# A change to a kernel

A Trainium2 kernel in raw Bass. Each change is traced through the code before it is run; then its result is given, and at the end why.

## The inputs

The reference program's inputs, by name, type and shape:

~~~text
x: float32 [6250, 256]
src: int32 [106250]
dst: int32 [106250]
edge_attr_16: float32 [106250, 16]
edge_attr_4: float32 [106250, 4]
edge_attr_64: float32 [106250, 64]
L0_gnn_W_up0: float32 [64, 64]
L0_gnn_W_up1: float32 [64, 64]
L0_gnn_M1: float32 [16, 64]
L0_gnn_M2: float32 [64, 64]
L0_gnn_M3: float32 [64, 64]
L0_gnn_M4: float32 [64, 256]
L0_gnn_W_lin0: float32 [64, 64]
L0_gnn_W_lin1: float32 [64, 64]
L0_gnn_Wsc0: float32 [64, 64]
L0_gnn_Wsc1: float32 [64, 64]
L0_gnn_Wc0: float32 [64, 5]
L0_gnn_Wc1: float32 [64, 4]
L0_gnn_WB0: float32 [64, 64]
L0_gnn_WB1: float32 [64, 64]
L0_gnn_gamma0: float32 [64]
L0_gnn_beta0: float32 [64]
L0_gnn_gamma1: float32 [64]
L1_gnn_W_src: float32 [256, 256]
L1_gnn_gamma: float32 [256]
L1_gnn_beta: float32 [256]
L2_gnn_W: float32 [256, 256]
L2_gnn_W_e: float32 [64, 256]
L2_gnn_att_src: float32 [8, 32]
L2_gnn_att_dst: float32 [8, 32]
L2_gnn_att_edge: float32 [8, 32]
L2_gnn_bias: float32 [256]
L2_gnn_gamma: float32 [256]
L2_gnn_beta: float32 [256]
L3_gnn_W: float32 [256, 256]
L3_gnn_att_src: float32 [8, 32]
L3_gnn_att_dst: float32 [8, 32]
L3_gnn_bias: float32 [256]
L3_gnn_gamma: float32 [256]
L3_gnn_beta: float32 [256]
~~~

## The kernel

This version passes the check below. Parts that the changes do not touch are left out, as marked.

~~~python
from contextlib import ExitStack
import numpy as np
import concourse.bass as bass
from concourse import mybir
F32 = mybir.dt.float32
BF16 = mybir.dt.bfloat16
I32 = mybir.dt.int32
ALU = mybir.AluOpType
ACT = mybir.ActivationFunctionType
AX = mybir.AxisListType
DVE = mybir.EngineType.DVE
PE = mybir.EngineType.PE
ds = bass.ds
P = 128
N, E, D = 6250, 106250, 256
NT = 49
# ... lines 17 to 21 left out
ST = ET + NT
Z = 7
SP_ = Z * P
C = 64
H, CH = 8, 32
HW = CH + 1
TW = H * HW
G = 7
NG = NT // G
FAR = 1.0e6
PAD = 1 << 20
LOW = -1.0e38
EPS = 1e-5
U = 16
NB = ST // U
U2 = 8
# ... lines 38 to 44 stand in the diff
HD = 2 * HQ * (U + 1) + P + 1
KP = U + 16
class Count:
    def __init__(self, sem):
        self.sem, self.base, self.n = sem, 0, 0
    def inc(self, ins, by=1):
        ins.then_inc(self.sem, by)
        self.n += by
        return ins
    def value(self):
        return self.base + self.n
    def set(self, base):
        self.base, self.n = base, 0
def scope(nc, sems, gathers=()):
    es = ExitStack()
    got = {s: es.enter_context(nc.semaphore(s)) for s in sems}
# ... lines 61 to 107 left out
def later(i):
    return not isinstance(i, int) or i > 0
def known(eng, value):
    return value if isinstance(value, int) else eng.lower_val(value)
def reach(eng, sem, value):
    if not isinstance(value, int) or value > 0:
# ... lines 114 to 116 left out
def tiles(ap):
    return ap.rearrange("(t p) f -> p t f", p=P)
def wide(t):
    return t.rearrange("p a d -> p (a d)")
class Projection:
    names = ["w", "fold", "st", "ag", "ep", "sq", "rc", "h", "tr", "ht", "mm", "o", "st0", "st1", "kp", "sum", "sc"]
    def __init__(self, nc, k, tag, s, es, outputs, width, split=False, att=None, self_score=False):
        self.nc, self.k, self.outputs, self.split, self.att, self.self_score = nc, k, outputs, split, att, self_score
        self.S = {n: s[tag + n] for n in self.names}
# ... lines 126 to 151 left out
    def moments(self, v, t):
        nc, S, b = self.nc, self.S, t % 2
        for g in range(G):
            ins = nc.vector.bn_stats(self.raw[:, g, :], self.k.x[:, t * G + g, :])
        ins.then_inc(S["st"], 1)
        v.wait_ge(S["st"], t + 1)
# ... lines 158 to 166 left out
        nc, S, k, at = self.nc, self.S, self.k, slice(t * G, (t + 1) * G)
# ... lines 168 to 172 left out
    def work(self, a, n):
        nc, S, k = self.nc, self.S, self.k
# ... lines 175 to 177 left out
        sc, sh = k.rstd[:, n:n + 1], k.shift[:, n:n + 1]
        if self.split:
            nc.scalar.activation(hv[:, 0:C], xv[:, 0:C], ACT.Relu, bias=sh, scale=sc)
            nc.scalar.activation(hv[:, C:D].rearrange("p (x c) -> p x c", x=3),
                                 xv[:, C:D].rearrange("p (c x) -> p x c", x=3), ACT.Relu, bias=sh, scale=sc
                                 ).then_inc(S["h"], 1)
        else:
            nc.scalar.activation(hv, xv, ACT.Relu, bias=sh, scale=sc).then_inc(S["h"], 1)
# ... lines 186 to 195 left out
        to, of = self.hT[:, n % 2, :, :].rearrange("p q c -> p (q c)"), self.psT[:, n % 2, 0:2 * P]
# ... lines 197 to 213 left out
        nc, S, t = self.nc, self.S, n // G
# ... lines 215 to 227 left out
    def store(self, eng, t):
        eng.wait_ge(self.S["o"], (t + 1) * G)
        for table, off, wd in self.outputs:
            eng.dma_start(tiles(table[t * G * P:(t + 1) * G * P, :]), self.o[:, t % 2, :, off:off + wd]
# ... lines 232 to 236 left out
        nc, S, w = self.nc, self.S, self.w
# ... lines 238 to 253 left out
                                   ).then_inc(self.S["kp"], 1)
    def scores(self, v):
        nc, k, c, rest = self.nc, self.k, Count(self.S["sc"]), self.rest
        def step(ins):
            c.inc(ins)
            v.wait_ge(c.sem, c.value())
        v.wait_ge(self.S["kp"], NG)
        a_dst = self.kept[:, :, 0:H]
        step(nc.vector.tensor_copy(k.recv[:, :, 0:H], a_dst))
        step(nc.vector.tensor_tensor(rest[:, 0], a_dst, k.recv[:, :, 0:H], ALU.subtract))
        step(nc.vector.tensor_copy(k.recv[:, :, H:2 * H], rest[:, 0]))
        step(nc.vector.tensor_tensor(rest[:, 1], rest[:, 0], k.recv[:, :, H:2 * H], ALU.subtract))
        step(nc.vector.tensor_copy(k.recv[:, :, 2 * H:3 * H], rest[:, 1]))
        if self.self_score:
            step(nc.vector.tensor_tensor(rest[:, 0], a_dst, self.kept[:, :, H:2 * H], ALU.add))
            step(nc.vector.scalar_tensor_tensor(out=k.own[:, :, :], in0=rest[:, 0], scalar=0.2, in1=rest[:, 0],
# ... lines 270 to 276 stand in the diff
    with es:
        S = {n: s["prep_" + n] for n in names + soft}
        def sb(name, shape, dt=F32):
            return es.enter_context(nc.sbuf_tensor("prep_" + name, shape, dt))
        dstn = sb("dstn", [83, 10, P], I32)
        lastf = sb("lastf", [83, 10])
        zero = sb("zero", [1, P])
        pad = sb("pad", [1, P], I32)
        neg = sb("neg", [1, 1], I32)
        thri = sb("thri", [P, NT], I32)
        thr = sb("thr", [P, NT])
        onei = sb("onei", [P, NT], I32)
        ones1 = sb("ones1", [P, NT])
        svi = sb("svi", [P, Z], I32)
        sv = sb("sv", [P, Z])
        ioti = sb("ioti", [P, P], I32)
# ... lines 293 to 312 left out
        run = sb("run", [P, 2, Z, P])
# ... lines 314 to 323 left out
        ct = sb("ct", [NB, 1])
        heads = sb("heads", [NB, HD])
        usew = sb("usew", [NB, P])
        whole = sb("whole", [P, Z], I32)
# ... lines 328 to 335 left out
        def _(sp):
# ... lines 337 to 339 left out
            for off in (0, 2):
                if off:
                    sp.wait_ge(S["pa"], 32)
                for lo, hi in ((1, 817), (817, FT)):
                    e0 = lo * P - 1 + off
                    sp.dma_start(k.dst_tab[lo:hi, off:off + P], k.dst[e0:e0 + (hi - lo) * P].rearrange("(t p) -> t p", p=P)
                                 ).then_inc(S["pd" if off else "pa"], 16)
# ... lines 347 to 355 left out
            for t_, ap in zip(tail, (k.rbf, k.sh)):
                sp.dma_start(t_[:, :], ap[FT * P:E, :].rearrange("e f -> (e f)").partition_broadcast(P)).then_inc(S["tl"], 16)
            sp.wait_ge(S["sc"], 2)
            sp.dma_start(k.dst_rows.rearrange("(m q) p -> q m p", q=P), relb[:, :, :]).then_inc(S["st"], 16)
# ... lines 360 to 362 left out
            sp.dma_start(row[:, :], k.meta[0:1]).then_inc(S["ml"], 16)
            sp.dma_start(nextp[:, 0:Z - 1], k.meta[1, 1:1 + (Z - 1) * P].rearrange("(m q) -> q m", q=P),
                         allow_slow_non_contiguous=True).then_inc(S["nx"], 16)
            sp.dma_start(nextp[0:P - 1, Z - 1:Z], k.meta[1, (Z - 1) * P + 1:SP_].rearrange("(m q) -> q m", q=P - 1),
                         allow_slow_non_contiguous=True).then_inc(S["nx"], 16)
            for a in range(3):
                sp.dma_start(by[:, a, :], k.meta[1 + a, 0:ST].rearrange("(b u) -> b u", u=U)).then_inc(S["hd"], 16)
            sp.dma_start(lastp[1:NB, :], k.meta[2, 0:ST].rearrange("(b u) -> b u", u=U)[0:NB - 1, U - 1:U],
                         allow_slow_non_contiguous=True).then_inc(S["hd"], 16)
            sp.wait_ge(S["sl"], 6)
            sp.dma_start(k.lines.rearrange("(m q) f -> q m f", q=P), lines[:, :, :]).then_inc(S["st"], 16)
# ... lines 374 to 376 left out
            for a in (3, 4):
                sp.dma_start(by[:, a, :], k.meta[1 + a, 0:ST].rearrange("(b u) -> b u", u=U)).then_inc(S["hd"], 16)
            sp.wait_ge(S["cv"], 4)
            sp.dma_start(k.heads, heads[:, :]).then_inc(S["st"], 16)
            sp.wait_ge(S["st"], 16 * 3)
            pj.stored(sp)
        @block.gpsimd
        def _(g):
# ... lines 385 to 405 left out
            for m in range(Z):
                at = bass.IndirectOffsetOnAxis(ap=ti[:, m:m + 1], axis=0)
                g.indirect_dma_start(dsti[:, m, :], None, k.dst_tab, at).then_inc(S["gd"], 16)
            for m in range(Z):
                at = bass.IndirectOffsetOnAxis(ap=ti[:, m:m + 1], axis=0)
                g.indirect_dma_start(srci[:, m, :], None, k.src_tab, at).then_inc(S["gr"], 16)
            def put(m):
                b = m % 3
                g.wait_ge(S[f"g{b}"], 32 * (m // 3 + 1))
                if m == Z - 1:
                    g.wait_ge(S["fx"], 2)
                g.dma_start(k.rbf_steps[m * P:(m + 1) * P, :], extra[b][:, :]).then_inc(S[f"e{b}"], 16)
                g.dma_start(k.sh_steps[m * P:(m + 1) * P, :], extrs[b][:, :]).then_inc(S[f"e{b}"], 16)
            for m in range(Z):
                b = m % 3
                at = bass.IndirectOffsetOnAxis(ap=whole[:, m:m + 1], axis=0)
                if m >= 3:
                    g.wait_ge(S[f"e{b}"], 32 * (m // 3))
                if m >= 2:
                    g.wait_ge(pj.S["o"], (m - 1) * G)
                for to, ap in ((extra, k.rbf), (extrs, k.sh)):
                    g.indirect_dma_start(to[b][:, :], None, ap[0:FT * P, :].rearrange("(t p) f -> t (p f)", p=P), at
                                         ).then_inc(S[f"g{b}"], 16)
                if m >= 1:
                    put(m - 1)
            put(Z - 1)
            for b in range(3):
# ... lines 433 to 439 stand in the diff
            pj.load(a, load_weights)
            pj.root(a, 0)
            pj.root(a, 1)
            for n in range(NT + 2):
                if n < NT:
                    pj.work(a, n)
                if n >= 2:
                    pj.evacuate(a, n - 2)
                    if (n - 2) % G == G - 1:
                        pj.store(a, (n - 2) // G)
                if n % G == 3 and 2 <= n // G + 1 < NG:
                    pj.root(a, n // G + 1)
        @block.tensor
        def _(pe):
            def turned():
                pe.wait_ge(S["gs"], 1)
                for m in range(Z):
                    nc.tensor.transpose(ps[m // 4][:, m % 4 * P:(m % 4 + 1) * P], srcf[:, m, :], k.ident[:, :])
                pe.wait_ge(S["sc"], 1)
                for m in range(Z):
                    nc.tensor.transpose(ps[2 + m // 4][:, m % 4 * P:(m % 4 + 1) * P], rel[:, m, :], k.ident[:, :])
                pe.wait_ge(S["mt"], 1)
                nc.tensor.transpose(ps[1][0:4 * Z, 3 * P:4 * P], meta[:, :, :].rearrange("p a m -> p (a m)"),
                                    k.ident[:, :]).then_inc(S["tr"], 1)
            def turned2():
                pe.wait_ge(S["mt"], 2)
                nc.tensor.transpose(ps[0][0:2 * Z, 0:P], meta2[:, :, :].rearrange("p a m -> p (a m)"), k.ident[:, :]
                                    ).then_inc(S["tr"], 1)
            def turned3():
                pe.wait_ge(S["ct"], 2)
                nc.tensor.transpose(ps[2][0:1, 0:NB], ct[:, :], k.ident[0:NB, 0:NB])
                nc.tensor.transpose(ps[2][:, 64:64 + NB], usew[:, :], k.ident[0:NB, 0:NB]).then_inc(S["tr"], 1)
            pe.wait_ge(S["pool"], 10)
# ... lines 473 to 485 stand in the diff
                    turned3()
        @block.vector
        def _(v):
            c = Count(S["v"])
            def step(ins):
                c.inc(ins)
                v.wait_ge(c.sem, c.value())
            def each(t, n, m):
                return t.unsqueeze(n).broadcast_to(m)
            def project(n0, n1):
                for n in range(n0, n1):
# ... lines 497 to 503 stand in the diff
            v.wait_ge(S["pool"], 9)
            c.inc(nc.vector.tensor_copy(thr[:, :], thri[:, :]))
            c.inc(nc.vector.tensor_copy(ones1[:, :], onei[:, :]))
            c.inc(nc.vector.tensor_copy(sv[:, :], svi[:, :]))
            c.inc(nc.vector.tensor_copy(k.iota[:, :], ioti[:, :]))
            c.inc(nc.vector.tensor_copy(k.lane[:, :], pi[:, :]))
            v.wait_ge(S["ld"], 32)
            step(nc.vector.tensor_copy(lastf[:, :], dstn[:, :, P - 1]))
            step(nc.vector.tensor_tensor(cmp[:, :, :], each(lastf[:, :], 1, [83, NT, 10]),
                                         each(thr[0:83, :], 2, [83, NT, 10]), ALU.is_lt))
            nc.vector.tensor_reduce(cnt[:, :], cmp[:, :, :], AX.X, ALU.add).then_inc(S["cnt"], 1)
            v.wait_ge(S["c"], 1)
            step(nc.vector.tensor_tensor(pos[:, :], ps[0][:, 0:NT], ones1[:, :], ALU.add))
            step(nc.vector.tensor_tensor(big[:, :, :], each(sv[:, :], 2, [P, Z, NT]), each(pos[:, :], 1, [P, Z, NT]),
                                         ALU.is_gt))
            step(nc.vector.tensor_reduce(xs[:, :], big[:, :, :], AX.X, ALU.add))
            step(nc.vector.tensor_tensor(big[:, :, :], each(sv[:, :], 2, [P, Z, NT]), each(pos[:, :], 1, [P, Z, NT]),
                                         ALU.is_equal))
            step(nc.vector.tensor_reduce(ise[:, :], big[:, :, :], AX.X, ALU.add))
            step(nc.vector.tensor_tensor(tf[:, :], sv[:, :], xs[:, :], ALU.subtract))
            step(nc.vector.tensor_tensor(tf[:, :], tf[:, :], ise[:, :], ALU.subtract))
            nc.vector.tensor_scalar(whole[:, :], tf[:, :], float(FT - 1), None, ALU.min)
# ... lines 526 to 535 stand in the diff
                                         each(thr[:, 1:NT], 1, [P, Z, NT - 1]), ALU.is_ge))
            step(nc.vector.tensor_reduce(jm[:, :], big[:, :, 1:NT], AX.X, ALU.add))
            step(nc.vector.scalar_tensor_tensor(out=use[:, :], in0=xs[:, :], scalar=float(P), in1=dstf[:, :, 1],
                                                op0=ALU.mult, op1=ALU.is_le))
            step(nc.vector.tensor_tensor(use[:, :], use[:, :], ise[:, :], ALU.mult))
            step(nc.vector.tensor_tensor(base[:, :], xs[:, :], jm[:, :], ALU.subtract))
            step(nc.vector.tensor_tensor(base[:, :], base[:, :], ise[:, :], ALU.mult))
            step(nc.vector.tensor_tensor(jm[:, :], base[:, :], jm[:, :], ALU.add))
            step(nc.vector.tensor_scalar(base[:, :], jm[:, :], float(P), None, ALU.mult))
            step(nc.vector.scalar_tensor_tensor(out=base[:, :], in0=use[:, :], scalar=FAR, in1=base[:, :],
                                                op0=ALU.mult, op1=ALU.add))
            nc.vector.tensor_tensor(rel[:, :, :], dstf[:, :, 1:P + 1], each(base[:, :], 2, [P, Z, P]), ALU.subtract
                                    ).then_inc(S["sc"], 1)
            v.wait_ge(S["sc"], 1)
            nc.vector.tensor_copy(relb[:, :, :], rel[:, :, :]).then_inc(S["sc"], 1)
            v.wait_ge(S["gr"], 16 * Z)
            nc.vector.tensor_copy(srcf[:, :, :], srci[:, :, :]).then_inc(S["gs"], 1)
            step(nc.vector.tensor_tensor(npen[:, :, 0:P], dstf[:, :, 1:P + 1], dstf[:, :, 0:P], ALU.not_equal))
            step(nc.vector.tensor_scalar(base[:, :], use[:, :], LOW, -LOW, ALU.mult, ALU.add))
            step(nc.vector.tensor_tensor(npen[:, :, 0:P], npen[:, :, 0:P], each(base[:, :], 2, [P, Z, P]), ALU.mult))
            c.inc(nc.vector.tensor_copy(meta[:, 0, :], jm[:, :]))
            c.inc(nc.vector.tensor_scalar(meta[:, 1, :], npen[:, :, 0], -1.0, None, ALU.mult))
            c.inc(nc.vector.tensor_copy(meta[:, 2, :], dstf[:, :, P]))
            step(nc.vector.tensor_scalar(meta[:, 3, :], use[:, :], LOW, None, ALU.mult))
            v.sem_inc(S["mt"], 1)
            v.wait_ge(S["tr"], 1)
            nc.vector.tensor_copy(metaT[:, :], ps[1][0:4 * Z, 3 * P:4 * P]).then_inc(S["me"], 1)
            c.inc(nc.vector.tensor_copy(k.src_of[:, 0:4 * P], ps[0][:, 0:4 * P]))
# ... lines 564 to 570 stand in the diff
            step(nc.vector.tensor_scalar(npen[:, :, P], nextp[:, :], -1.0, None, ALU.mult))
            for m in range(Z):
                c.inc(nc.vector.tensor_tensor_scan(run[:, 0, m, :], none[:, :], npen[:, m, 0:P], 0.0, ALU.add, ALU.max))
                c.inc(nc.vector.tensor_tensor_scan(run[:, 1, m, :][:, ::-1], none[:, :], npen[:, m, 1:P + 1][:, ::-1], 0.0,
                                                   ALU.add, ALU.max))
                project(SECOND + m, SECOND + m + 1)
            v.wait_ge(c.sem, c.value())
            nc.vector.tensor_scalar(lines[:, :, 0:P + 1], npen[:, :, :], -1.0, None, ALU.mult).then_inc(S["sl"], 1)
            project(SECOND + Z, SECOND + Z + 1)
            for a in range(2):
                nc.vector.tensor_scalar(lines[:, :, P + 1 + a * P:P + 1 + (a + 1) * P], run[:, a, :, :], -1.0, None,
                                        ALU.mult).then_inc(S["sl"], 1)
                project(SECOND + Z + 1 + a, SECOND + Z + 2 + a)
            nc.vector.tensor_scalar(meta2[:, 0, :], run[:, 0, :, P - 1], -1.0, None, ALU.mult).then_inc(S["sl"], 1)
            nc.vector.tensor_scalar(meta2[:, 1, :], run[:, 1, :, 0], -1.0, None, ALU.mult).then_inc(S["sl"], 1)
            nc.vector.tensor_tensor(lines[:, :, 3 * P + 1:LW], dstf[:, :, 1:P + 1], dstf[:, :, 2:P + 2], ALU.not_equal
                                    ).then_inc(S["sl"], 1)
            project(SECOND + Z + 3, SECOND + Z + 4)
            v.wait_ge(S["sl"], 6)
# ... lines 590 to 592 left out
            project(FOURTH, THIRD)
            K = U + 1
            nc.vector.memset(heads[:, 0:2 * HQ * K], LOW).then_inc(S["ct"], 1)
            v.wait_ge(S["hd"], 16 * 6)
            v.wait_ge(S["ct"], 1)
            for a in range(2):
                rows_ = heads[:, a * HQ * K:(a + 1) * HQ * K].rearrange("b (h u) -> b h u", u=K)
                nc.vector.tensor_copy(rows_[:, :, 1 - a:K - a], each(by[:, 3 + a, :], 1, [NB, HQ, U])).then_inc(S["cv"], 1)
            step(nc.vector.tensor_tensor(big2[:, 1:NT], lastp[:, :].broadcast_to([NB, NT - 1]), thr[0:NB, 1:NT], ALU.is_ge))
            step(nc.vector.tensor_reduce(ct[:, :], big2[:, 1:NT], AX.X, ALU.add))
            step(nc.vector.scalar_tensor_tensor(out=lastp[:, :], in0=ct[:, :], scalar=-float(P), in1=lastp[:, :],
                                                op0=ALU.mult, op1=ALU.add))
            nc.vector.tensor_scalar(heads[:, 2 * HQ * K:2 * HQ * K + P], k.iota[0:NB, :], lastp[:, 0:1], None,
                                    ALU.is_equal).then_inc(S["cv"], 1)
            nc.vector.tensor_scalar(heads[:, HD - 1:HD], by[:, 0, 0:1], -1.0, None, ALU.is_ge).then_inc(S["cv"], 1)
            step(nc.vector.tensor_copy(usew[:, :].rearrange("b (h u) -> b h u", u=U), each(by[:, 2, :], 1, [NB, H, U])))
            v.sem_inc(S["ct"], 1)
            v.wait_ge(S["tr"], 3)
            nt = k.node_of[:, :].rearrange("o (b u) -> o b u", u=KP)
            c.inc(nc.vector.tensor_copy(nt[:, :, 0:U], row[:, 0:ST].rearrange("o (b u) -> o b u", u=U)))
# ... lines 613 to 619 stand in the diff
                last = to[(Z - 1) % 3][:, 0:n]
# ... lines 621 to 626 stand in the diff
        pj = Projection(nc, k, tag, s, es, outputs, width, att=att, self_score=self_score)
        S = pj.S
        block = es.enter_context(nc.Block())
        @block.sync
        def _(sp):
            pj.load(sp, load_weights)
            for t in range(NG):
                pj.store(sp, t)
            pj.stored(sp)
        @block.scalar
        def _(a):
            pj.root(a, 0)
            for n in range(NT + 2):
                if n < NT:
                    pj.work(a, n)
                if n >= 2:
# ... lines 643 to 674 left out
def aggregate(nc, k, tag, w_e, att_edge):
# ... lines 676 to 678 left out
    with es:
        S = {n: s[tag + n] for n in names + ["gat0", "gat1", "gat2", "gat3"]}
# ... lines 681 to 685 left out
        Q = U2 // 2
        HALF = W // 2
        NF = (ET + EU - 1) // EU
        idx = [sb(f"idx{b}", [P, U2], I32) for b in range(4)]
        rows = [sb(f"rows{b}", [P, U2, W]) for b in range(4)]
        sel = [sb(f"sel{b}", [P, U2, P]) for b in range(4)]
# ... lines 692 to 703 left out
        i_sem, r_sem = [S[f"idx{b}"] for b in range(4)], [S[f"gat{b}"] for b in range(4)]
        per = 16 * U2
        AGE = 4
        def eras(eng, body):
            for t in range(AGE):
                body(t, t, 0, True)
            with eng.Fori(1, (NF - 1) // AGE) as i:
                for c in range(AGE):
                    body(i * AGE + c, c, i, True)
            for t in range((NF - 1) // AGE * AGE, NB2):
                body(t, t % AGE, t // AGE, t < NF)
        def turns(c, i):
            return i * (AGE // 4) + c // 4
        @block.sync
        def _(sp):
            for o in (0, 1):
                sp.dma_start(we[o * C:(o + 1) * C, :], w_e).then_inc(S["w"], 16)
            sp.dma_start(av[:, :], att_edge.rearrange("h c -> (h c)").partition_broadcast(P)).then_inc(S["w"], 16)
            def load(t, c, i, left):
# ... lines 723 to 729 stand in the diff
                    sp.dma_start(f[b][:, :, :], tiles(k.attr[ds(t * (EU * P), EU * P), :])).then_inc(f_sem[b], 16)
                elif left:
                    whole = FT - t * EU
                    sp.dma_start(f[b][:, 0:whole, :], tiles(k.attr[t * EU * P:FT * P, :])).then_inc(f_sem[b], 16)
                    sp.dma_start(f[b][0:LE, whole, :], k.attr[FT * P:E, :]).then_inc(f_sem[b], 16)
            eras(sp, load)
        @block.gpsimd
# ... lines 737 to 750 stand in the diff
        def _(pe):
            def turn(t, b, n):
                pe.wait_ge(f_sem[b], n * 16 + (32 if isinstance(t, int) and t == NF - 1 else 16))
                reach(pe, S["fe"], t)
                for j in range(EU // 2):
                    nc.tensor.transpose(psF[:, j * P:(j + 1) * P],
                                        f[b][:, 2 * j:2 * j + 2, :].rearrange("p u f -> p (u f)"), k.ident[:, :])
            def attribute(t, b):
                pe.wait_ge(S["fe"], t + 1)
                reach(pe, S["ev"], t)
                return nc.tensor.matmul(psS[:, :], V[:, :], fT[:, b, :], start=True, stop=True)
            def sums(t, b, half):
                reach(pe, S["acc"], t * U2 + Q * (half - 1))
                to = psA[:, half]
                for n in range(Q):
# ... lines 766 to 773 left out
            def multiply(t, c, i, left):
# ... lines 775 to 781 left out
                if not isinstance(t, int) or 1 <= t <= NF:
# ... lines 783 to 788 left out
        def _(a):
# ... lines 790 to 793 left out
            def result(t, b, n):
                a.wait_ge(S["hb"], t + 2)
                if later(n):
# ... lines 797 to 800 left out
                a.dma_start(k.edge_tab[ds(t * EU, EU), :].rearrange("(n r) (h e) -> (r h) n e", r=2, h=H),
                            res[:, b, :, :]).then_inc(e_sem[b], 16)
            def one_hot(t, b):
                reach(a, S["hb"], t - 3)
                for u in range(U2):
                    ins = nc.scalar.activation(sel[b][:, u, :], k.iota[:, :], ACT.Abs, bias=k.dst_in[:, ds(t * U2 + u, 1)],
# ... lines 807 to 811 left out
            def body(t, c, i, left):
                if left:
                    leave(t, c % 4, turns(c, i))
                if not (isinstance(t, int) and t >= NB2 - 2):
                    one_hot(t + 2, (c + 2) % 4)
                if not isinstance(t, int) or 1 <= t <= NF:
# ... lines 818 to 824 left out
        def _(v):
# ... lines 826 to 838 left out
            def add(t, c, i, left):
                _, at = nc.values_load_multi_w_load_instructions(
                    k.node_tile[0:1, ds(t * U2, U2)], engines=[DVE], min_val=0, max_val=NT - 1,
                    skip_runtime_bounds_check_because="made in prepare() from counts of at most NT - 1")
                for half in range(2):
                    v.wait_ge(S["hb" if half else "ha"], t + 1)
                    of = psA[:, half]
                    for n in range(Q):
                        u = half * Q + n
                        ready = known(v, t * U2 + u)
                        to = wide(k.acc[:, ds(at[u], 1), :])
# ... lines 850 to 854 left out
                        if u == 0 and isinstance(t, int) and t == 0:
# ... lines 856 to 863 left out
def convolve(nc, k, tag):
# ... lines 865 to 868 left out
    QB = UC // 2
    EC = QB * P
    with es:
        S = {n: s[tag + n] for n in names + gats}
# ... lines 873 to 876 left out
        idx = [sb(f"idx{b}", [P, UC], I32) for b in range(2)]
        rbf = [sb(f"rbf{b}", [P, UC, 16]) for b in range(2)]
        sh = [sb(f"sh{b}", [P, UC, 4]) for b in range(2)]
        rows = [sb(f"rows{b}", [P, 2, 4, D]) for b in range(2)]
        sel = [sb(f"sel{b}", [P, UC, P]) for b in range(2)]
# ... lines 882 to 896 left out
        i_sem = [S["idx0"], S["idx1"]]
        g_sem = [[S["gat00"], S["gat01"]], [S["gat10"], S["gat11"]]]
        lr_sem, ls_sem = [S["lr0"], S["lr1"]], [S["ls0"], S["ls1"]]
        def batches(eng, body):
            for t in range(2):
                body(t, t % 2, t // 2)
            with eng.Fori(1, NBC // 2 - 3) as i:
                for b in range(2):
                    body(i * 2 + b, b, i)
            for t in range(NBC - 6, NBC):
                body(t, t % 2, t // 2)
        def is_one(t):
            return not isinstance(t, int) or t < NBC
        def place(n):
            return n % 2 * 2 + n // 2
        def rbf_load(eng, t, b):
            eng.dma_start(rbf[b][:, :, :], k.rbf_steps[ds(t * UC, UC), :].rearrange("t (e f) -> e t f", f=16)
# ... lines 914 to 922 stand in the diff
            def load(t, b, i):
                if later(i):
                    for m in range(2):
                        sp.wait_ge(g_sem[b][m], i * 64)
                    sp.dma_start(idx[b][:, :], k.src_of[:, ds(t * UC, UC)]).then_inc(i_sem[b], 16)
                if later(i):
                    sp.wait_ge(S["sk"], (t - 1) * 2)
                sp.dma_start(sh[b][:, :, :], k.sh_steps[ds(t * UC, UC), :].rearrange("t (e f) -> e t f", f=4)
                             ).then_inc(ls_sem[b], 16)
            pairs(sp, NBC, load)
        @block.gpsimd
        def _(g):
# ... lines 935 to 941 stand in the diff
                        g.wait_ge(S["tp"], t * 2 + (m - 1))
# ... lines 943 to 949 stand in the diff
        def _(a):
            def stage(q, t, b):
                n, free = (("rt", "m1"), ("m1", "m2"), ("m2", "m3"), ("m3", None))[q]
                a.wait_ge(S[n], t + 1)
                if free is not None:
                    reach(a, S[free], t - 1)
                else:
                    reach(a, S["tp"], (t - 1) * 2)
                to = (rT, r1, r2, r3)[q][b]
                nc.scalar.activation(to[:, :], psM[:, b, 0:P] if q == 0 else psM[:, b, :],
                                     ACT.Copy if q == 0 else ACT.Silu).then_inc(S[("rx", "a1", "a2", "a3")[q]], 1)
            def spread(t, b, i, m):
                if m == 0:
                    a.wait_ge(ls_sem[b], i * 16 + 16)
                a.wait_ge(g_sem[b][m], i * 64 + 64)
# ... lines 965 to 984 left out
            for t in range(2):
                stage(0, t, t)
                rbf_load(a, t + 2, t)
# ... lines 988 to 991 left out
            rbf_load(a, 4, 0)
# ... lines 993 to 995 left out
            def body(t, b, i):
# ... lines 997 to 999 left out
                if is_one(t + 3):
                    stage(0, t + 3, 1 - b)
                    if is_one(t + 5):
                        rbf_load(a, t + 5, 1 - b)
# ... lines 1004 to 1014 left out
        def _(pe):
            pe.wait_ge(S["w"], 16 * (UC + 6))
# ... lines 1017 to 1043 left out
            def multiply(t, b, m):
                pe.wait_ge(S["msg"], t * 2 + (m + 1))
                pe.wait_ge(S["sel"], t + 1)
                for q in range(2):
                    reach(pe, S["acc"], t * UC + (4 * m + 2 * q - 2))
# ... lines 1049 to 1086 left out
        def _(v):
            nc.vector.memset(k.acc[:, :, 0:D], 0.0).then_inc(S["cl"], 1)
            v.wait_ge(S["w"], 16 * (UC + 6))
            inv3 = float(1.0 / np.sqrt(np.float32(3.0)))
            nc.vector.tensor_scalar(m4[:, 3 * C:], m4[:, 3 * C:], inv3, None, ALU.mult).then_inc(S["wf"], 1)
            def select(t, b, i):
                reach(v, S["mm"], (t - 1) * 4)
                nc.vector.tensor_tensor(sel[b][:, :, :], k.iota[:, :].unsqueeze(1).broadcast_to([P, UC, P]),
                                        k.dst_in[:, ds(t * UC, UC)].unsqueeze(2).broadcast_to([P, UC, P]),
# ... lines 1096 to 1119 left out
            def tiles_of(at, n):
                return nc.values_load_multi_w_load_instructions(
                    k.node_tile[0:1, ds(at, n)], engines=[DVE], min_val=0, max_val=NT - 1,
                    skip_runtime_bounds_check_because="made in prepare() from counts of at most NT - 1")[1]
            def add(t, m, at):
                for q in range(2):
                    v.wait_ge(S["mm"], t * 4 + (2 * m + q + 1))
                    for u in range(2):
                        ready = known(v, t * UC + (4 * m + 2 * q + u))
                        to = wide(k.acc[:, ds(at[2 * q + u], 1), 0:D])
                        ins = nc.vector.tensor_tensor(to, to, psA[:, q, u, :], ALU.add)
                        if isinstance(t, int) and t + m + q + u == 0:
# ... lines 1132 to 1136 left out
            def body(t, b, i):
                first = isinstance(t, int) and t == 0
                products(t, b, i, 0)
                at = [None] * 4 + list(tiles_of(0, 4)) if first else list(tiles_of(t * UC - 4, UC))
                if not first:
# ... lines 1142 to 1149 left out
def contract(nc, k, tag):
    names = ["w", "skip0", "skip1", "tr", "at", "lin", "a", "sq", "c", "b", "out", "o", "vs", "pt", "pq"]
    es, s = scope(nc, [tag + n for n in names])
    with es:
        S = {n: s[tag + n] for n in names}
# ... lines 1155 to 1187 left out
        def _(sp):
# ... lines 1189 to 1192 left out
            for g in range(NQ):
                reach(sp, S["o"], 2 * (g - 1))
                n = min(8, NT - 8 * g)
                sp.dma_start(skip[g % 2][:, 0:n, :], tiles(k.skip[8 * g * P:(8 * g + n) * P, :])
# ... lines 1197 to 1347 left out
def batch_norm(nc, k, tag, gammas, betas, vectors, ptag, load_weights, outputs, att=None):
# ... lines 1349 to 1352 left out
    with es:
        S = {n: s[tag + n] for n in names}
# ... lines 1355 to 1401 left out
        else:
            @block.gpsimd
            def _(g):
                for m in range(Z):
                    b = m % 2
                    reach(g, S[f"e{b}"], 16 * (m // 2))
                    g.indirect_dma_start(score[b][:, :], None, k.edge_tab,
                                         bass.IndirectOffsetOnAxis(ap=k.tile_of[:, m:m + 1], axis=0)
# ... lines 1410 to 1441 left out
        def _(pe):
            def total(t, b, i, more):
                pe.wait_ge(S["y"], t + 1)
                first = t == 0
                for g in range(G):
                    n = LN if t * G + g == NT - 1 else P
                    ins = nc.tensor.matmul(ps[:, 0, 0:D], k.ones[0:n, :], row(t * G + g)[0:n, :], start=first and g == 0,
# ... lines 1449 to 1459 left out
            def total2(t, b, i, more):
                pe.wait_ge(S["sq"], t + 1)
                first = t == 0
                for g in range(G):
                    n = LN if t * G + g == NT - 1 else P
                    ins = nc.tensor.matmul(ps[:, 1, 0:wd], k.ones[0:n, :], sq[0:n, b, g, 0:wd], start=first and g == 0,
# ... lines 1466 to 1553 left out
def gat(nc, k, tag, edge, own):
# ... lines 1555 to 1558 left out
    with es:
        S = {n: s[tag + n] for n in names + ["ga0", "ga1", "ga2"]}
        RW = TW + (H if own else 0)
        K = U + 1
        HU = H * U
# ... lines 1564 to 1569 left out
        idx = [sb(f"idx{b}", [P, U], I32) for b in range(3)]
# ... lines 1571 to 1574 left out
        hd = [sb(f"hd{b}", [P, HD]) for b in range(3)]
# ... lines 1576 to 1580 left out
        sc = sb("sc", [HU, P])
# ... lines 1582 to 1588 left out
        of = sb("of", [P, HQ, K])
# ... lines 1590 to 1602 left out
        ix, lns, hds, aes, gas = ([S[n + str(b)] for b in range(3)] for n in ("ix", "ln", "hd", "ae", "ga"))
        quarter = [(S["q0"], 1), (S["q1"], 1), (S["q2"], 1), (S["dt"], 2)]
        scores, turned, others, factor = slice(3 * P, 4 * P), slice(0, P), slice(P, 2 * P), slice(3 * P, 3 * P + H)
# ... lines 1606 to 1612 left out
        def _(sp):
            def indices(t, b, i):
                if later(i):
                    sp.wait_ge(gas[b], i * full)
                sp.dma_start(idx[b][:, :], k.src_of[:, ds(t * U, U)]).then_inc(ix[b], 16)
            def load(t, b, i):
                if not (isinstance(t, int) and t == NB - 1):
                    indices(t + 1, (b + 1) % 3, i + (b + 1) // 3)
                reach(sp, S["oh"], t)
                sp.dma_start(bc[:, :], k.dst_rows[ds(t * U, U)].rearrange("t e -> (t e)").partition_broadcast(P)
                             ).then_inc(S["bc"], 16)
                if later(i):
                    sp.wait_ge(S["d"], t - 2)
                sp.dma_start(ln[b][:, 0:LU], k.lines[ds(t * U, U), 0:LU].unsqueeze(0).broadcast_to([H, U, LU])
                             ).then_inc(lns[b], 16)
                if edge:
                    sp.dma_start(ae[b][:, :], k.edge_steps[ds(t * U, U), :].rearrange("u (h e) -> h u e", h=H)
                                 ).then_inc(aes[b], 16)
# ... lines 1631 to 1649 stand in the diff
        def _(pe):
            def tiles_of(t):
                return nc.values_load_multi_w_load_instructions(
                    k.node_of[0:1, ds(t * KP, U)], engines=[PE], min_val=0, max_val=NT - 1,
                    skip_runtime_bounds_check_because="made in prepare() from counts of at most NT - 1")[1]
            def spread(t, at):
                pe.wait_ge(S["oh"], t + 1)
                reach(pe, S["z"], t)
                for u in range(U):
                    ins = nc.tensor.matmul(psE[:, u * 3 * H:(u + 1) * 3 * H], oneT[:, u * P:(u + 1) * P],
                                           wide(k.recv[:, ds(at[u], 1), :]), start=True, stop=True)
                ins.then_inc(S["sp"], 1)
            def sums(t, b, q):
                half = q // 2
                if q % 2 == 0:
# ... lines 1665 to 1682 left out
            def factors(t, b, i):
# ... lines 1684 to 1686 left out
                nc.tensor.matmul(psT[:, factor], hd[b][:, 2 * HQ * K:2 * HQ * K + P],
                                 ratio[:, :, :].rearrange("p q h -> p (q h)"), start=True, stop=True)
            def back(t):
# ... lines 1690 to 1693 left out
                nc.tensor.transpose(psT[:, turned], df[:, :], k.ident[:, :]).then_inc(S["dt"], 1)
            def body(t, b, i):
                before = (b - 1) % 3
                first = isinstance(t, int) and t == 0
                last_one = isinstance(t, int) and t == NB - 1
                if not last_one:
                    at = tiles_of(t + 1)
                if first:
# ... lines 1702 to 1718 left out
        def _(a):
            def one_hot(t, half):
                u0 = half * (U // 2)
                if not (isinstance(t, int) and t == 0):
                    summed(a, t - 1, half * 2 + 1)
                for u in range(u0, u0 + U // 2):
                    ins = nc.scalar.activation(sel[:, u, :], k.iota[:, :], ACT.Abs, bias=k.dst_in[:, ds(t * U + u, 1)],
# ... lines 1726 to 1730 left out
            def body(t, b, i):
                if not (isinstance(t, int) and t == 0):
# ... lines 1733 to 1741 left out
                nc.scalar.activation(by, psT[:, turned].rearrange("p (h u) -> p h u", h=H), ACT.Exp)
                nc.scalar.activation(psT[:, turned], psT[:, turned], ACT.Exp).then_inc(S["w"], 1)
# ... lines 1744 to 1747 left out
        def _(v):
# ... lines 1749 to 1771 left out
            def within(t, b, i):
                v.wait_ge(S["zt"], t + 1)
                v.wait_ge(lns[b], i * 16 + 16)
                useless = k.mask[:, ds(t, 1)]
# ... lines 1776 to 1782 left out
                nc.vector.scalar_tensor_tensor(out=sc[:, :], in0=zz[:, :], scalar=0.2, in1=zz[:, :], op0=ALU.mult,
                                               op1=ALU.max).then_inc(S["v"], 1)
                v.wait_ge(S["v"], t * 13 + 4)
                nc.vector.tensor_tensor_scan(fwd[:, :], ln[b][:, pen], sc[:, :], LOW, ALU.add, ALU.max
# ... lines 1787 to 1790 left out
            def between(t, b, i):
# ... lines 1792 to 1799 left out
                nc.vector.tensor_tensor_scan(line(ob)[:, ::-1], hd[b][:, HQ * K:2 * HQ * K][:, ::-1], line(tb)[:, ::-1],
                                             LOW, ALU.add, ALU.max).then_inc(S["v"], 1)
                nc.vector.tensor_tensor_scan(line(of), hd[b][:, 0:HQ * K], line(tf), LOW, ALU.add, ALU.max
# ... lines 1803 to 1810 left out
                nc.vector.tensor_scalar(arg[:, :], arg[:, :], 0.0, hd[b][:, HD - 1:HD], ALU.min, ALU.mult
# ... lines 1812 to 1817 left out
            def differ(t, b, i):
# ... lines 1819 to 1828 left out
                nc.vector.tensor_tensor(df[:, :], sc[:, :], mx[:, :], ALU.subtract).then_inc(S["d"], 1)
            def weigh(t, b, i):
                v.wait_ge(S["w"], t + 1)
                weight = psT[:, turned].rearrange("p (h u) -> p u h", h=H)
# ... lines 1833 to 1838 left out
            def add(t, at, q):
                summed(v, t, q)
                of = psA[:, q % 2]
                for n in range(Q):
                    u = q * Q + n
                    ready = known(v, t * U + u if u else t + 1)
                    to = wide(k.acc[:, ds(at[u], 1), :])
# ... lines 1846 to 1855 left out
            def rescale(t, at):
                v.wait_ge(S["w"], t + 1)
                v.wait_ge(S["acc"], t * U)
                to = wide(k.acc[:, ds(at[U], 1), 0:TW]).rearrange("p (h c) -> p h c", c=HW)
                nc.vector.scalar_tensor_tensor(out=to, in0=psT[:, factor].unsqueeze(2).broadcast_to([P, H, HW]),
                                               scalar=1.0, in1=to, op0=ALU.add, op1=ALU.mult).then_inc(S["rs"], 1)
            def tiles_of(t):
                return nc.values_load_multi_w_load_instructions(
                    k.node_of[0:1, ds(t * KP, K)], engines=[DVE], min_val=0, max_val=NT - 1,
                    skip_runtime_bounds_check_because="made in prepare() from counts of at most NT - 1")[1]
            def body(t, b, i):
                first = isinstance(t, int) and t == 0
                last_one = isinstance(t, int) and t == NB - 1
                after, more = (b + 1) % 3, i + (b + 1) // 3
                if first:
# ... lines 1871 to 1877 left out
                if not first:
                    add(t - 1, at, 0)
                between(t, b, i)
                if not first:
# ... lines 1882 to 1884 left out
                if first:
# ... lines 1886 to 1898 left out
def attend(nc, k, tag, bias, gamma, beta, own, out=None):
    names = ["row", "ld0", "ld1", "h", "d", "ex", "t", "y", "sa", "ag", "ep", "sq", "sh", "n", "u", "x", "s0", "s1", "ag2", "gm"]
    es, s = scope(nc, [tag + n for n in names])
    with es:
        S = {n: s[tag + n] for n in names}
# ... lines 1904 to 1938 left out
        def _(sp):
# ... lines 1940 to 1943 left out
            for t in range(NG):
                if own:
                    reach(sp, S["h"], t - 1)
                    sp.dma_start(mine[:, t % 2], tiles(k.sender_rows[t * G * P:(t + 1) * G * P, :])
                                 ).then_inc(S[f"ld{t % 2}"], 16)
            if out is not None:
                for t in range(NG):
                    sp.wait_ge(S["x"], t + 1)
                    n = min((t + 1) * G, NT - 1)
                    sp.dma_start(tiles(out[t * G * P:n * P, :]), k.x[:, t * G:n, :]).then_inc(S[f"s{t % 2}"], 16)
# ... lines 1954 to 1997 left out
        def _(v):
# ... lines 1999 to 2050 left out
            def finish(t):
                v.wait_ge(S["n"], t + 1)
                yt, xt = y[:, t % 2], k.x[:, group(t), :]
# ... lines 2054 to 2056 left out
                nc.vector.tensor_tensor(xt, xt, each(beta_row), ALU.add).then_inc(S["u"], 1)
                v.wait_ge(S["u"], t + 1)
                v.wait_ge(S["gm"], t + 1)
                nc.vector.tensor_tensor(xt, xt, yt, ALU.add).then_inc(S["x"], 1)
# ... lines 2061 to 2071 left out
def build(nc, ins, out):
    k = Net()
    k.x_in, k.src, k.dst = ins["x"], ins["src"], ins["dst"]
# ... lines 2075 to 2092 left out
    with ExitStack() as es:
# ... lines 2094 to 2097 left out
        k.src_of = sb("src_of", [P, SP_], I32)
# ... lines 2099 to 2139 left out
        for layer in (2, 3):
            g = {n[7:]: a for n, a in ins.items() if n.startswith(f"L{layer}_")}
            last = layer == 3
            if last:
                project(nc, k, "p3", by_heads("L3_gnn_W"), 2, [(k.sender_rows, 0, TW)], None,
# ... lines 2145 to 2160 left out
~~~

## The check

Each version is built for the chip and then run in the instruction-level simulator with its race detector on. The run must end, and the outputs must be finite and agree with the reference within bounds. A version can fail by a data race, a semaphore race, a deadlock, NaN or inf, wrong values, a read of memory that it has not written, or a refusal by the build. The simulator fills memory that was never written with NaN and refuses most reads of bytes that still belong to an earlier tile.

## Change 1, to the kernel above

~~~diff
--- before.py
+++ after.py
@@ -38,7 +38,7 @@
 NB2 = ST // U2
 UC = 8
 NBC = ST // UC
-SECOND, FOURTH, THIRD = 21, 32, 40
+EARLY, SECOND, FOURTH, THIRD, BLEND = 7, 21, 32, 40, 46
 EU = 8
 LW = 4 * P + 1
 HQ = H // 4
@@ -270,7 +270,7 @@
                                                 op0=ALU.mult, op1=ALU.max))
 def prepare(nc, k, load_weights):
     names = ["ld", "pd", "fill", "pool", "lf", "cnt", "c", "tile", "step", "gx", "gs", "f", "tr", "ev", "mt", "me", "ms",
-             "ml", "nx", "pn", "sc", "sl", "st", "hd", "v", "ct", "cv", "pa", "xl", "xt", "tl", "fx"]
+             "ml", "nx", "pn", "sc", "sl", "st", "hd", "v", "ct", "cv", "pa", "xt", "tl", "fx"] + [f"x{t}" for t in range(NG)]
     soft = ["gd", "gr"] + [n + str(b) for n in "ge" for b in range(3)]
     es, s = scope(nc, ["prep_" + n for n in names] + ["p0" + n for n in Projection.names],
                   [("prep_" + n, k.gathered.pop()) for n in soft])
@@ -433,7 +433,9 @@
                 g.wait_ge(S[f"e{b}"], 32 * ((Z + 2 - b) // 3))
         @block.scalar
         def _(a):
-            a.dma_start(k.x[:, 0:NT - 1, :], tiles(k.x_in[0:(NT - 1) * P, :])).then_inc(S["xl"], 16)
+            for t in range(NG):
+                lo, hi = t * G, min((t + 1) * G, NT - 1)
+                a.dma_start(k.x[:, lo:hi, :], tiles(k.x_in[lo * P:hi * P, :])).then_inc(S[f"x{t}"], 16)
             a.wait_ge(S["fill"], 5)
             a.wait_ge(pj.S["fold"], 1)
             a.dma_start(k.x[0:LN, NT - 1, :], k.x_in[(NT - 1) * P:N, :]).then_inc(S["xt"], 16)
@@ -473,13 +475,14 @@
             pe.wait_ge(S["fill"], 5)
             pe.wait_ge(S["cnt"], 1)
             nc.tensor.matmul(ps[0][:, 0:NT], k.ones[0:83, :], cnt[:, :], start=True, stop=True).then_inc(S["c"], 1)
-            turned()
             pe.wait_ge(pj.S["w"], 16 * 8)
             for n in range(NT + 1):
                 if n < NT:
                     pj.turn(pe, n)
                 if n >= 1:
                     pj.multiply(pe, n - 1)
+                if n == EARLY:
+                    turned()
                 if n == FOURTH:
                     turned2()
                 if n == THIRD:
@@ -497,7 +500,9 @@
                     pj.copy(v, n)
                     t = n // G
                     if n % G == G - 1 and t + 2 < NG:
-                        v.wait_ge(S["xt"], 16)
+                        v.wait_ge(S[f"x{t + 2}"], 16)
+                        if t + 2 == NG - 1:
+                            v.wait_ge(S["xt"], 16)
                         pj.moments(v, t + 2)
                     if n % G == 3 and 2 <= t + 1 < NG:
                         pj.norm(v, t + 1)
@@ -526,10 +531,11 @@
             nc.vector.tensor_scalar(ti[:, :], tf[:, :], float(ET - 1), None, ALU.min).then_inc(S["tile"], 1)
             nc.vector.tensor_scalar(tailed[:, 0:1], tf[:, Z - 1:Z], float(FT), None, ALU.is_ge)
             step(nc.vector.tensor_scalar(tailed[:, 1:2], tf[:, Z - 1:Z], float(FT), None, ALU.is_lt))
-            v.wait_ge(S["xl"], 16)
             for t in range(2):
+                v.wait_ge(S[f"x{t}"], 16)
                 pj.moments(v, t)
                 pj.norm(v, t)
+            project(0, EARLY)
             v.wait_ge(S["gd"], 16 * Z)
             step(nc.vector.tensor_copy(dstf[:, :, :], dsti[:, :, :]))
             step(nc.vector.tensor_tensor(big[:, :, 1:NT], dstf[:, :, 1:2].broadcast_to([P, Z, NT - 1]),
@@ -564,7 +570,7 @@
             c.inc(nc.vector.tensor_copy(k.src_of[:, 4 * P:Z * P], ps[1][:, 0:3 * P]))
             c.inc(nc.vector.tensor_copy(k.dst_in[:, 0:4 * P], ps[2][:, 0:4 * P]))
             c.inc(nc.vector.tensor_copy(k.dst_in[:, 4 * P:Z * P], ps[3][:, 0:3 * P]))
-            project(0, SECOND)
+            project(EARLY, SECOND)
             v.wait_ge(S["ml"], 16)
             c.inc(nc.vector.tensor_copy(k.node_tile[:, :], row[:, :]))
             v.wait_ge(S["nx"], 32)
@@ -613,7 +619,7 @@
             c.inc(nc.vector.memset(nt[:, NB - 1:NB, U], 0))
             c.inc(nc.vector.tensor_copy(nt[:, 0:NB - 1, U], ps[2][0:1, 1:NB]))
             step(nc.vector.tensor_copy(k.mask[:, :], ps[2][:, 64:64 + NB]))
-            project(THIRD, NT)
+            project(THIRD, BLEND)
             v.wait_ge(S[f"g{(Z - 1) % 3}"], 32 * ((Z - 1) // 3 + 1))
             v.wait_ge(S["tl"], 32)
             for t_, to, n in zip(tail, (extra, extrs), (LE * 16, LE * 4)):
@@ -621,6 +627,7 @@
                 step(nc.vector.tensor_scalar(t_[:, :], t_[:, :], tailed[:, 0:1], None, ALU.mult))
                 nc.vector.scalar_tensor_tensor(out=last, in0=last, scalar=tailed[:, 1:2], in1=t_[:, :], op0=ALU.mult,
                                                op1=ALU.add).then_inc(S["fx"], 1)
+            project(BLEND, NT)
 def project(nc, k, tag, load_weights, weight_loads, outputs, width, att=None, self_score=False):
     es, s = scope(nc, [tag + n for n in Projection.names])
     with es:
@@ -723,7 +730,8 @@
                 b, n = c % 4, turns(c, i)
                 if later(n):
                     sp.wait_ge(r_sem[b], n * per)
-                sp.dma_start(idx[b][:, :], k.src_of[:, ds(t * U2, U2)]).then_inc(i_sem[b], 16)
+                if later(n) or b:
+                    sp.dma_start(idx[b][:, :], k.src_of[:, ds(t * U2, U2)]).then_inc(i_sem[b], 16)
                 if left and later(n):
                     sp.wait_ge(S["ha"], t - 3)
                 if left and not (isinstance(t, int) and t == NF - 1):
@@ -737,14 +745,17 @@
         def _(g):
             def gather(t, c, i, left):
                 b, n = c % 4, turns(c, i)
-                g.wait_ge(i_sem[b], n * 16 + 16)
+                first = isinstance(t, int) and t == 0
+                if not first:
+                    g.wait_ge(i_sem[b], n * 16 + (16 if b else 0))
+                at = k.src_of if first else idx[b]
                 for u in range(U2):
                     if u % Q == 0:
                         if later(n):
                             g.wait_ge(S["hb" if u else "ha"], t - 1)
                         g.sem_inc(S["go"], 1)
                     g.indirect_dma_start(rows[b][:, u, 0:D], None, k.table,
-                                         bass.IndirectOffsetOnAxis(ap=idx[b][:, u:u + 1], axis=0)
+                                         bass.IndirectOffsetOnAxis(ap=at[:, u:u + 1], axis=0)
                                          ).then_inc(r_sem[b], 16)
             eras(g, gather)
         @block.tensor
@@ -914,9 +925,9 @@
                           ).then_inc(lr_sem[b], 16)
         @block.sync
         def _(sp):
-            for b in range(2):
-                sp.dma_start(idx[b][:, :], k.src_of[:, b * UC:(b + 1) * UC]).then_inc(i_sem[b], 16)
-                rbf_load(sp, b, b)
+            rbf_load(sp, 0, 0)
+            sp.dma_start(idx[1][:, :], k.src_of[:, UC:2 * UC]).then_inc(i_sem[1], 16)
+            rbf_load(sp, 1, 1)
             sp.wait_ge(S["wf"], 3)
             for n in range(UC):
                 sp.dma_start(m1[n * 16:(n + 1) * 16, n // 2, n % 2 * C:(n % 2 + 1) * C], k.w["M1"]).then_inc(S["w"], 16)
@@ -935,7 +946,10 @@
             for w in (m1, m2, m3):
                 g.memset(w[:], 0.0).then_inc(S["wf"], 1)
             def gather(t, b, i):
-                g.wait_ge(i_sem[b], i * 16 + 16)
+                first = isinstance(t, int) and t == 0
+                if not first:
+                    g.wait_ge(i_sem[b], i * 16 + (16 if b else 0))
+                at = k.src_of if first else idx[b]
                 for m in range(2):
                     if later(i):
                         g.wait_ge(S["x"], t * 2 + (m - 3))
@@ -943,7 +957,7 @@
                     g.sem_inc(S["go"], 1)
                     for n in range(4):
                         g.indirect_dma_start(rows[b][:, m, place(n), :], None, k.table,
-                                             bass.IndirectOffsetOnAxis(ap=idx[b][:, 4 * m + n:4 * m + n + 1], axis=0)
+                                             bass.IndirectOffsetOnAxis(ap=at[:, 4 * m + n:4 * m + n + 1], axis=0)
                                              ).then_inc(g_sem[b][m], 16)
             pairs(g, NBC, gather)
         @block.scalar
@@ -1631,19 +1645,21 @@
                 if later(i):
                     sp.wait_ge(S["dt"], t - 2)
                 sp.dma_start(hd[b][:, :], k.heads[ds(t, 1), :].broadcast_to([P, HD])).then_inc(hds[b], 16)
-            indices(0, 0, 0)
             triples(sp, NB, load)
         @block.gpsimd
         def _(g):
             def gather(t, b, i):
-                g.wait_ge(ix[b], i * 16 + 16)
+                first = isinstance(t, int) and t == 0
+                if not first:
+                    g.wait_ge(ix[b], i * 16 + (16 if b else 0))
+                at = k.src_of if first else idx[b]
                 behind = {0: (S["dt"], t - 1), 5: (S["zt"], t), 9: (S["q1"], t - 1), 14: (S["dt"], t)}
                 for u in range(U):
                     if u in behind:
                         reach(g, *behind[u])
                         g.sem_inc(S["go"], 1)
                     g.indirect_dma_start(rows[b][:, u, 0:TW], None, k.sender_rows,
-                                         bass.IndirectOffsetOnAxis(ap=idx[b][:, u:u + 1], axis=0)
+                                         bass.IndirectOffsetOnAxis(ap=at[:, u:u + 1], axis=0)
                                          ).then_inc(gas[b], 16)
             triples(g, NB, gather)
         @block.tensor
~~~

### Trace

1. The hunks, in order.
- Constants EARLY=7 and BLEND=46 are added.
- prepare's semaphore list loses "xl" and gains x0..x6.
- The scalar queue loads `k.x` in seven DMAs, one semaphore each.
- PE's `turned()` (banks ps[0..3]) moves to after n == 7 of the projection loop.
- Vector's `project` waits on x{t+2}, and on xt for group 6 only.
- Vector's first moments wait on x0 and x1, and `project(0, EARLY)` comes before the gd wait.
- `project(EARLY, SECOND)` replaces `project(0, SECOND)`.
- The tail is split at BLEND around the fx blend.
- aggregate, convolve and gat drop the first load of idx[0]. Gather 0 reads `k.src_of`, and the waits for b=0 become n*16.

2. Extents of the x loads. G=7 and NT=49, so t=0 covers tiles 0..6, t=5 covers 35..41, and t=6 covers 42 to min(49, 48), tiles 42..47. Their union is the old 0..47. Rows end at 48*128=6144, below N=6250. Tile 48 still comes from the xt DMA, after fill and fold. Each x semaphore receives one 16 and is waited at 16, so no two DMAs share a count, as the DMA page of the Trainium skill asks.

3. Can moments read `k.x` before it lands? `moments(v, t)` reads tiles 7t..7t+6. Groups 0 and 1 wait on x0 and x1. In `project`, n=6 gives t=0 and waits x2; n=13 waits x3; n=34 gives t=4, waits x6 and also xt before group 6. Only group 6 holds tile 48, so groups 2..5 do not need xt. The activations read `k.x` using `k.rstd` and `k.shift`, which derive from these moments. The exact wait lies in omitted lines 175-177, and the diff leaves the norm chain before it alone.

4. Does a printed line still use "xl"? The increment and the one printed wait are both removed. No other printed line names it.

5. Does moving `turned()` make a cycle? PE runs turn(0), turn(1), multiply(0), and so on to turn(7), multiply(6), then `turned()`. By then turn(7) needs ACT's work(7), with group 1 normed, and a half of psT (index n%2) freed by copy(5). multiply(6) needs copy(6). Vector has run moments and norm for groups 0 and 1 and then copies 0..6 in `project(0, EARLY)`, so PE can reach `turned()`.

ACT issues root 0 and 1 first, then work(7) at n=7, after evacuate(4). That needs multiply(4), which PE issues at n=5. Nothing there waits on `turned()`.

6. What does `turned()` need? It waits on gs, sc and mt. Vector raises them after gd and gr, with no printed wait on PE after copy(6). GpSimd issues all 14 dst and src gathers before its loop whose `m >= 2` step waits o ≥ 7, so gd and gr cannot be stuck behind o. Vector then waits tr ≥ 1, raised by the last transpose of `turned()`, and goes on to copy(7). PE first needs copy(7) for multiply(7) at n=8. The order closes without a loop.

7. Could copies 0..6 stall on norm? In `project`, n=3 has t+1=1, so no norm runs. n=6 runs moments(2), after norm(0), the last user of parity 0. n=10 runs norm(2), inside `project(EARLY, SECOND)`. ACT issues root(2) at n=10 after evacuate(8). That needs multiply(8) at PE n=9, which needs copy(8), already issued by Vector before n=10. n=17 is the same pattern one group later.

8. Are PSUM banks or earlier waits lost? Formerly PE reached turn(0) after gs, sc and mt. turn(0) still depends on ACT's h, and ACT passes fill and fold before work; `pe.wait_ge(pj.S["w"], 16 * 8)` stays ahead of the loop. The ps[0] transposes overwrite the count matmul that Vector read for `pos`. Vector waits on that read through `step` long before gs, so the overwrite is ordered. Vector reads ps[0..3] after tr ≥ 1, while PE goes on with turn(8) into psT, the overlap that existed before with turn(0). turned2 at n=32 waits mt ≥ 2, after those reads. PSUM allocation is left out and not altered.

9. Does the blend split hang? Vector now reaches fx after copy(45). It waits g0 ≥ 96, which needs the m=6 gathers, which need o ≥ 35, met by evacuate(34). Before m=6, put(4) and put(5) need only their own gathers; put(6) alone waits fx ≥ 2. PE and ACT do not wait on GpSimd there. `project(46, 49)` then runs copies 46..48, with no moments (n=48 has t+2=8) and no norm. PE and ACT hold for copy(46) until the blend ends, and the blend needs nothing later than o=35. `project` covers 0..7, 7..21, the single calls 21..31, 32..40, 40..46 and 46..49, each n once.

10. aggregate counts. `if later(n) or b:` skips only t=0. i_sem[0] then gets 16 at t=4 (n=1), and the gather waits 1*16+0=16. At n=5 it waits 80 after five loads. For b=1..3, n=0 waits 16 and n=1 waits 32, with two loads. The reload of idx[0] at n=1 waits r_sem[0] ≥ 128, which the eight gathers of t=0 raise. `left` and the f loads are outside the new `if`.

11. convolve and gat counts. The prologue loads idx[1] only; load at i=1 adds 16 to i_sem[0], and the gather waits 16. `rbf_load` for b=0 and 1 stays. In gat, load(0) issues indices(1, 1, 0): ix[1]=16, waited at 0*16+16. load(2) issues indices(3, 0, 1) after gas[0] ≥ full: ix[0]=16, waited at 16. A later trip, t=6, waits 32 after the second load. pairs and triples are left out; `t*2 + (m - 3)` under later(i), and the `isinstance(t, int) and t == 0` tests, fit a peeled first trip.

12. Does direct use of `k.src_of` read the right bytes? Gather 0 reads columns 0..7, 0..7 and 0..15, exactly what idx[0] would have held. It is an int32 SBUF column as offset, like `k.tile_of[:, m:m + 1]` already used in batch_norm. The bytes are written by Vector in prepare, in an earlier block, and the printed later code only reads them. The columns of `rows[0]` that these gathers write are first written by them.

13. Weighing. No cycle, short count or unfilled read came out. The riskiest new access is PE's `turned()` inside the loop against Vector's wait for tr, closed by `project(0, EARLY)` supplying copies 0..6 before gs, sc and mt. The omitted waits in Projection leave some doubt. The forecast is that it passes.

Verdict before the run: it passes the check (chance of passing: 86 in 100).

### Result

The version passed the check. It also gave the right result on a Trainium2 chip.

## Why change 1 passed

A near version failed with a data race:

~~~text
RaceCondition: Single-core race (core 0)
WRITE(c0idx0) without proper synchronization with prior op WRITE(c0idx0) that updates c0idx0 to 16, but this WRITE only waited on c0idx0 >= 0. Both are SDMA packets (numbered per (queue, engine) ring, over the whole run, in the order their producers registered them): prior is packets on HWDGE queue of SP (qSPDynamicHW) engines 0,1,2,3,4,5,6,7,8,9,10,11,12,13,14,15 (#29 on engine 0); current is packets on HWDGE queue of SP (qSPDynamicHW) engines 0,1,2,3,4,5,6,7,8,9,10,11,12,13,14,15 (#43 on engine 0): same ring (engine 0), but no packet from #29 up to (not including) #43 carries DMB or WB, and  [cut]
[cut]
~~~

From that version to this one:

~~~diff
--- before.py
+++ after.py
@@ -731,5 +731,6 @@
                 if later(n):
                     sp.wait_ge(r_sem[b], n * per)
-                sp.dma_start(idx[b][:, :], k.src_of[:, ds(t * U2, U2)]).then_inc(i_sem[b], 16)
+                if later(n) or b:
+                    sp.dma_start(idx[b][:, :], k.src_of[:, ds(t * U2, U2)]).then_inc(i_sem[b], 16)
                 if left and later(n):
                     sp.wait_ge(S["ha"], t - 3)
@@ -747,5 +748,5 @@
                 first = isinstance(t, int) and t == 0
                 if not first:
-                    g.wait_ge(i_sem[b], n * 16 + 16)
+                    g.wait_ge(i_sem[b], n * 16 + (16 if b else 0))
                 at = k.src_of if first else idx[b]
                 for u in range(U2):
@@ -925,7 +926,7 @@
         @block.sync
         def _(sp):
-            for b in range(2):
-                sp.dma_start(idx[b][:, :], k.src_of[:, b * UC:(b + 1) * UC]).then_inc(i_sem[b], 16)
-                rbf_load(sp, b, b)
+            rbf_load(sp, 0, 0)
+            sp.dma_start(idx[1][:, :], k.src_of[:, UC:2 * UC]).then_inc(i_sem[1], 16)
+            rbf_load(sp, 1, 1)
             sp.wait_ge(S["wf"], 3)
             for n in range(UC):
@@ -948,5 +949,5 @@
                 first = isinstance(t, int) and t == 0
                 if not first:
-                    g.wait_ge(i_sem[b], i * 16 + 16)
+                    g.wait_ge(i_sem[b], i * 16 + (16 if b else 0))
                 at = k.src_of if first else idx[b]
                 for m in range(2):
@@ -1645,5 +1646,4 @@
                     sp.wait_ge(S["dt"], t - 2)
                 sp.dma_start(hd[b][:, :], k.heads[ds(t, 1), :].broadcast_to([P, HD])).then_inc(hds[b], 16)
-            indices(0, 0, 0)
             triples(sp, NB, load)
         @block.gpsimd
@@ -1652,5 +1652,5 @@
                 first = isinstance(t, int) and t == 0
                 if not first:
-                    g.wait_ge(ix[b], i * 16 + 16)
+                    g.wait_ge(ix[b], i * 16 + (16 if b else 0))
                 at = k.src_of if first else idx[b]
                 behind = {0: (S["dt"], t - 1), 5: (S["zt"], t), 9: (S["q1"], t - 1), 14: (S["dt"], t)}
~~~

The easiest place to break was the index buffer of slot 0. Gather 0 now reads `k.src_of` and skips its index wait. In the near version the first load of `idx[0]` still ran, and no gather took its semaphore before the slot was loaded again. The reload in the aggregate loop waits only `sp.wait_ge(r_sem[b], n * per)`, that is 128 at n=1. Gather 0 raises that count without proof that the first load had landed.

Two SP writes to one slot were then unordered. The message says so: the prior WRITE updates `c0idx0` to 16, and the later one waited only on `c0idx0 >= 0`. Both are packets of the SP queue, with no DMB or WB between. `c0idx0` fits the `idx0` semaphore of aggregate or convolve; which one is not printed.

The deciding rule is in the message and agrees with the DMA page of the Trainium skill: one queue or engine does not order two DMAs that write the same bytes; the completion semaphore does. Before the change, gather 0's `g.wait_ge(i_sem[b], n * 16 + 16)` gave that link.

Here `if later(n) or b:`, the dropped convolve load and the removed `indices(0, 0, 0)` leave no first write. The first load of slot 0 is the reload, and `n * 16 + (16 if b else 0)` counts it.

The trace in hindsight. Steps 10 and 11 decided it: they recount the slot 0 loads and the gather waits, correctly (16 at n=1, 80 at n=5). Neither asks whether two writes of `idx[0]` are ordered, so the risk that the near run shows is closed only by implication; step 13 ranks `turned()` above it.

Step 9 is false in "Before m=6, put(4) and put(5) need only their own gathers": `put(m - 1)` follows the gathers of m, so put(5) comes after those of m=6. The finding stands, since put(5) does not wait on fx.

Steps 3, 4, 8, 9 and 11 rested partly on left-out lines (work's wait, other uses of xl, PSUM layout, ACT and PE waits, pairs and triples). The pass settles the doubt over Projection's waits for this check.

To carry over. When a consumer stops waiting on a DMA's semaphore because it reads the source directly, check whether that DMA still writes a buffer that is reloaded later: its completion wait may have been the only link between the two writes. If the load is dropped as well, recount the later waits on that semaphore.
